# A change to a kernel

A Trainium2 kernel in raw Bass. Each change is traced through the code before it is run; then its result is given, and at the end why.

## The inputs

The reference program's inputs, by name, type and shape:

~~~text
x: float32 [16, 64, 256]
ctx_1024: float32 [16, 1601, 256]
L0_xattn_Wq: float32 [256, 256]
L0_xattn_bq: float32 [256]
L0_xattn_Wk: float32 [256, 256]
L0_xattn_bk: float32 [256]
L0_xattn_Wv: float32 [256, 256]
L0_xattn_bv: float32 [256]
L0_xattn_Wo: float32 [256, 256]
L0_xattn_bo: float32 [256]
L0_xattn_w1: float32 [64, 3]
L0_xattn_b1: float32 [64]
L0_xattn_w2: float32 [64, 64]
L0_xattn_b2: float32 [64]
L0_xattn_w3: float32 [1, 64]
L0_xattn_b3: float32 [1]
L0_attn_ln_g: float32 [256]
L0_attn_ln_b: float32 [256]
L0_attn_mix_w: float32 [256, 1, 3]
L0_attn_mix_b: float32 [256]
L0_attn_Wi: float32 [256, 256]
L0_attn_bi: float32 [256]
L0_attn_Wsin: float32 [256, 64]
L0_attn_bsin: float32 [64]
L0_attn_Wd: float32 [256, 64]
L0_attn_bd: float32 [64]
L0_attn_Wsel: float32 [256, 64]
L0_attn_bsel: float32 [64]
L0_attn_Wso: float32 [64, 256]
L0_attn_bso: float32 [256]
L0_attn_Wg: float32 [256, 256]
L0_attn_bg: float32 [256]
L0_attn_Wout: float32 [256, 256]
L0_attn_bout: float32 [256]
L0_ffn_w_gate: float32 [704, 256]
L0_ffn_w_up: float32 [704, 256]
L0_ffn_w_down: float32 [256, 704]
~~~

## The kernel

This version passes the check below. Parts that the changes do not touch are left out, as marked.

~~~python
from contextlib import ExitStack
import concourse.bass as bass
from concourse import mybir
ALU = mybir.AluOpType
ACT = mybir.ActivationFunctionType
AX = mybir.AxisListType
F32 = mybir.dt.float32
F32R = mybir.dt.float32r
I32 = mybir.dt.int32
P = 128
B = 16
SQ = 64
D = 256
DB = D // P
NTOK = B * SQ
TILES = NTOK // P
H = 16
HD = D // H
SK = 1601
NPAIR = H // 2
PPB = NPAIR // DB
QT4 = H // 4
RT = P // PPB
CH = [(0, 400), (400, 400), (800, 400), (1200, 401)]
NCH = len(CH)
CW = max(w for _, w in CH)
KTILES = (SK + P - 1) // P
KLAST = SK - (KTILES - 1) * P
GW = 4 * P
S1U = NCH * NPAIR
VU = (KTILES + 1) // 2
S2U = VU * PPB
DH = 64
SD = 64
FF = 704
FT = (FF + P - 1) // P
FLAST = FF - (FT - 1) * P
FC = FF // 2
QB = 16
EPS = 1e-5
NPR = 5
VR = D + D // 2
NKF = 2
LOG_T_MAX = 2.302585092994046
LOG_T_MIN = -LOG_T_MAX
STEPS = S1U
HALF = P // 2
def before(u):
    return (u - 3, 0) if u >= 3 else ((S1U - 3, S1U - 2, S1U - 1)[(u + 1) % 3], 1)
PJ_PLAN = [(2, ("k", 4, 0)), (5, ("v", 4, 0)), (7, ("k", 5, 0)), (9, ("v", 5, 0)), (10, ("m",)), (12, ("k", 6, 0)),
           (14, ("v", 6, 0)), (17, ("k", 0, 1)), (19, ("v", 0, 1)), (21, ("k", 1, 1)), (23, ("v", 1, 1)),
           (25, ("k", 2, 1)), (27, ("v", 2, 1)), (29, ("k", 3, 1)), (31, ("v", 3, 1))]
N_M = sum(w[0] == "m" for _, w in PJ_PLAN)
N_OLD = sum(w[0] != "m" and w[-1] == 0 for _, w in PJ_PLAN)
N_NEW = len(PJ_PLAN) - N_M - N_OLD
CTX_AT = {3: (5, 0), 7: (6, 0), 10: (0, 1), 15: (1, 1), 20: (2, 1), 24: (3, 1), 28: (4, 1)}
UNTIL = [(lo + w - 1) // (2 * P) for lo, w in CH]
S2_AT = [14 + v for v in range(S2U)]
STATS_AT = [1, 3, 7, 9]
MLP_AT = {4: 0, 5: 1, 6: 2}
N_MLP = len(MLP_AT)
W_AT, GELU_AT, C_AT = 2, 5, 8
FIN_AT = [12, 13]
COL = {}
for _n, _w in [("bq", 2), ("bk", 2), ("bv", 2), ("b1", 1), ("b2", 1), ("b3", 1), ("ln_g", 2), ("ln_b", 2),
               ("mix_w", 6), ("mix_b", 2), ("bi", 2), ("bsin", 1), ("bd", 1), ("bsel", 1), ("bso", 2), ("bg", 2)]:
    COL[_n] = sum(w for _, w in COL.values()), _w
NCOL = sum(w for _, w in COL.values())
NCST = 4
QN = 10
WQ_CALLS = 6
WT_USES = 9
TL_USES = 15
NCONST, NLATE = 11 + 2 + 16, 8
SC_DIFF, SC_SUMS, SC_VAR, SC_CLIP, SC_N = 2, 5, 15, 16, 22
FIN_PV, FIN_N = 4, 8
SETUP_HALVES = 6
SETUP_MV = SETUP_LN = SETUP_HALVES + 2 * TILES
WQ_SLOT = {0: {6: 0, 12: 1, 18: 2, 24: 3}, 1: {10: 4, 16: 5}}
W_SLOT = {1: {12: 0, 14: 1, 16: 2, 18: 3, 21: 4, 24: 5}, 2: {12: 6, 14: 7, 16: 8}}
T_AT = {"wo": 15, "h_t": 21, "state": 24, "u": 26, "g": 28, "y": 30, "out": 32, "x_t": 41, "gate0": 43, "up0": 46,
        "gate1": 48, "up1": 51, "h_t0": 58, "h_t1": 60, "down": 62}
LN_AT = [17, 19, 34]
QUANT_AT = {LN_AT[2] + 1: (0, range(0, 3)), LN_AT[2] + 2: (0, range(3, 7)), LN_AT[2] + 3: (0, range(7, 10)),
            **{T_AT["up1"] + 2 + i: (1, range(2 * i, 2 * i + 2)) for i in range(5)}}
TD_STEPS = ["x1a", "x1", "bn2", "ag2", "xin", "bn3", "base", "ag3", "h0", "c1g0", "c1g1", "c2g0", "c2g1", "c3g0",
            "c3g1", "dec", "dec2", "drive", "selh", "zero", "scan", "ss", "gg", "y0", "y1", "zm", "zt", "x2a", "x2",
            "bn4", "ag4", "xn4", "gate0", "up0", "gate1", "up1", "outs"]
TD = {n: i for i, n in enumerate(TD_STEPS)}
TD_N = len(TD_STEPS)
TA_STEPS = ["ht0", "ht1", "xst", "dec", "sel", "u0", "u1", "g0", "g1", "xq", "th0", "th1", "hq0", "hq1"]
TA = {n: i for i, n in enumerate(TA_STEPS)}
TA_N = len(TA_STEPS)
class Slot:
    def __init__(self, it, r, b=None):
        self.it, self.r, self.b = it, r, b
        self.first = 1 if b is None else 0
        self.par = r % 2
        self.tail = b is None or b >= 3
    def lin(self, k, c=0):
        return self.it * (2 * k) + (2 * k * self.first + k * self.r + c)
    def tile(self, k, c=0):
        return self.it * k + (c - k + k * self.first)
    def prev(self):
        if self.b is None:
            return Slot(self.it, self.r - 1)
        return Slot((self.b - 2) // 2, 1 + (self.b - 2) % 2, self.b - 1)
    def unit(self, step, lag):
        return (self, step - lag) if step >= lag else (self.prev(), STEPS + step - lag)
    def second(self, step, lag):
        at, s = (step - lag, self)
        if at < S2_AT[0]:
            at, s = STEPS + at, self.prev()
        return s, (S2_AT.index(at) if at in S2_AT else S2U)
    def td(self, name):
        return self.tile(TD_N, 1 if name is None else TD[name] + 2)
    def ta(self, name):
        return self.tile(TA_N, TA[name] + 1)
    def tl(self, use):
        return self.tile(TL_USES, use + 1)
    def qc(self, call):
        return self.tile(2 * QN, QN * (WQ_CALLS + call + 1))
    def q32(self, off):
        return self.it * 128 + 128 * ((self.r + off) // 2 + 1 + self.first)
    def loads(self, w, off):
        return self.it * (16 * VU) + 16 * (VU * self.first + (VU * (self.r + off) + w) // 2 + 1)
    def context_at(self, step):
        return step in CTX_AT and self.has(*((-1, B - 2) if CTX_AT[step][1] else (0, B - 1)))
    def place(self, w, off):
        return (self.par + off + w) % NKF
    def has(self, lo, hi):
        return self.b is None or lo <= self.b <= hi
    def pj(self, n):
        if self.b is None:
            return self.lin(N_M + N_OLD + N_NEW, N_NEW + N_OLD + N_NEW - (N_M + N_OLD + N_NEW) + n)
        full = N_M + N_OLD + N_NEW
        if self.b == -1:
            return n
        if self.b == 0:
            return N_NEW + n
        if self.b <= B - 1:
            return N_NEW + N_OLD + N_NEW + full * (self.b - 1) + n
        return N_NEW + N_OLD + N_NEW + full * (B - 2) + N_M + N_OLD + n
    def after(self, what):
        return next(use + 1 for _, use, w in self.plan() if w == what)
    def plan(self):
        got = []
        for step, what in PJ_PLAN:
            if what[0] == "m":
                ok = self.has(1, B)
            elif what[-1] == 0:
                ok = self.has(0, B - 1)
            else:
                ok = self.has(-1, B - 2)
            if ok:
                got.append((step, self.pj(len(got)), what))
        return got
def need(eng, sem, value):
    if isinstance(value, int) and value <= 0:
        return
    eng.wait_ge(sem, value)
def run(eng, slot):
    for b in (-1, 0, 1, 2):
        slot(Slot((b - 1) // 2, 1 + (b - 1) % 2, b))
    with eng.bass.Fori(0, B // 2 - 2, engines=(eng.engine,), hint_back_edge=True) as it:
        slot(Slot(it, 1))
        slot(Slot(it, 2))
    for b in range(B - 1, B + 3):
        slot(Slot((b - 1) // 2, 1 + (b - 1) % 2, b))
def build(nc, t, q_dram, out):
    ctx = ExitStack()
    with ctx:
        def sb(name, shape, dt=F32):
            return ctx.enter_context(nc.sbuf_tensor(name, shape, dt))
        def ps(name):
            return ctx.enter_context(nc.psum_tensor(name, [P, 512], F32))
        def sem(name):
            return ctx.enter_context(nc.semaphore(name))
# ... lines 179 to 202 left out
        cr = sb("cr", [P, NKF, 2, DB, 2 * P], F32R)
        kt = [sb(f"kt{i}", [P, DB, SK + 1]) for i in range(2)]
        vt = [sb(f"vt{i}", [P, KTILES * VR]) for i in range(2)]
        xs = xn = vt[0][:, 0:TILES * D].rearrange("p (a b) -> p a b", b=D)
        xnt = vt[1][:, 0:TILES * D].rearrange("p (g n) -> p g n", g=DB)
        def vblocks(i):
            return vt[i][:, :].rearrange("p (k n) -> p k n", n=3 * HD)
        def vhead(i, k, m, g, r, j):
            at = VR * k + 3 * HD * (4 * g + 2 * (r // 2) + j) + HD * (r % 2)
            return vt[i][0:m, at:at + 2 * HD]
        qbd = [sb(f"qbd{i}", [P, DB, P]) for i in range(2)]
        q2bd = sb("q2bd", [P, DB, P])
        sx = sb("sx", [P, DB, P])
        shrow = sb("shrow", [P, DB, P], F32R)
        ones_r = sb("ones_r", [P, P], F32R)
        ering = sb("ering", [P, 3, CW])
        pring = sb("pring", [P, NPR, GW])
# ... lines 220 to 242 left out
        def part(n):
            taken[0] += n
            return late[:, taken[0] - n:taken[0]]
        xt, x1, xin, h0, x2 = (part(D) for _ in range(5))
        xn4, outs = xin, h0
        mixt, ut, gt, zt, xqt = (part(DB * P).rearrange("p (a b) -> p a b", b=P) for _ in range(5))
        rows = part(2 * D).rearrange("p (a b) -> p a b", b=D)
        ht = part(DB * 2 * (SQ + 2)).rearrange("p (g b n) -> p g b n", g=DB, b=2)
        th = part(FC)
        hb = part(FF)
        qa = sb("qa", [P, 3 * D])
        hqt = qa[:, :].rearrange("p (a b) -> p a b", b=P)
        qm = sb("qm", [P, 3 * D])
        sdt = qm[0:SD, :].rearrange("p (a b) -> p a b", b=P)
        qs = sb("qs", [P, 3, 3 * D // QB])
        s1p = [ps(f"s1p{i}") for i in range(3)]
        s2p = [ps(f"s2p{i}") for i in range(2)]
        pvp = ps("pvp")
        pjp = ps("pjp")
        tlp = ps("tlp")
        consts_in = sem("consts_in")
        late_in = sem("late_in")
        xt_in = sem("xt_in")
        ctx_in = [sem(f"ctx_in{i}") for i in range(NKF)]
        ctx_hi, ctx_lo = sem("ctx_hi"), sem("ctx_lo")
        q_out = sem("q_out")
        q_in = [sem(f"q_in{i}") for i in range(2)]
        q_zero = sem("q_zero")
        ht_zero = sem("ht_zero")
        setup = sem("setup")
        setup_act = sem("setup_act")
        setup_pool = sem("setup_pool")
        setup_pe = sem("setup_pe")
        s1_full, s1_max, s1_exp, s1_sum = (sem(n) for n in ("s1_full", "s1_max", "s1_exp", "s1_sum"))
        pj_full, pj_free = sem("pj_full"), sem("pj_free")
        ks_ready = sem("ks_ready")
        mlp_full, mlp_free = sem("mlp_full"), sem("mlp_free")
        sc = sem("sc")
        w_ready, c_ready = (sem(n) for n in ("w_ready", "c_ready"))
        s2_full, s2_exp, pv_done = (sem(n) for n in ("s2_full", "s2_exp", "pv_done"))
        vt_ones = sem("vt_ones")
        fin_c = sem("fin_c")
        qc = sem("qc")
        tl_full = sem("tl_full")
        wt_full, wt_out = sem("wt_full"), sem("wt_out")
        td = sem("td")
        tg = sem("tg")
        ta = sem("ta")
        out_done = sem("out_done")
        def col(name, k=0, n=P):
            return cols[0:n, COL[name][0] + k:COL[name][0] + k + 1]
        block = ctx.enter_context(nc.Block())
        def span(start, size):
            return slice(start, start + size) if isinstance(start, int) else bass.ds(start, size)
        @block.sync
        def _(sp):
            def rowblocks(name):
                return t[name].rearrange("(c p) n -> p c n", p=P)
            sp.dma_start(xs[:, :, :], rowblocks("x")).then_inc(consts_in, 16)
            for w, n in ((wq, "wq"), (wk, "wk"), (wv, "wv")):
                sp.dma_start(w[:, :, :], rowblocks(n)).then_inc(consts_in, 16)
            for w, n in ((ident, "ident"), (blockmask, "blockmask"), (cols, "cols"),
                         (w2s, "w2"), (w3b, "w3b")):
                sp.dma_start(w[:, :], t[n]).then_inc(consts_in, 16)
            sp.dma_start(w1b[:, :, :], t["w1b"]).then_inc(consts_in, 16)
            sp.dma_start(cst[:, :], t["cst"][:, 0:NCST]).then_inc(consts_in, 16)
            head = t["cst"][:, NCST:NCST + QT4 * H].rearrange("p (g i h) -> p g i h", g=DB, i=2)
            for i in range(2):
                half = slice(HALF * i, HALF * i + HALF)
                sp.dma_start(hmask[half, :, :], head[half, :, i, :]).then_inc(consts_in, 16)
            order = t["wo"].rearrange("(g n a i e) d -> g i a e n d", g=DB, n=2, a=2, i=2)
            bias = t["cols"].rearrange("(n a i e) m -> i a e n m", n=2, a=2, i=2)
            for q in range(8):
                g, i, a = q // 4, q // 2 % 2, q % 2
                rows_ = slice(HD * q, HD * q + HD)
                lo = COL["bv"][0]
                sp.dma_start(wo[rows_, :, :], order[g, i, a, :, :, :]).then_inc(consts_in, 16)
                sp.dma_start(bvs[rows_, :, :], bias[i, a, :, :, lo:lo + DB]).then_inc(consts_in, 16)
            def load_context(w, place, batch):
                lo = 2 * P * w
                n = min(2 * P, SK - lo)
                sp.dma_start(stage[:, place, :, 0:n], t["ctx"][batch, :, lo:lo + n]
                             .rearrange("a (c p) k -> p (a c) k", p=P)).then_inc(ctx_in[place], 16)
            for w in range(NKF):
                load_context(w, w, slice(0, 1))
            sp.wait_ge(setup_act, 8)
            sp.dma_start(q_dram.rearrange("(g p) n -> p g n", p=P), qt).then_inc(q_out, 16)
            sp.wait_ge(q_out, 16)
            def load_queries(par, start):
                src = q_dram[:, span(start, SQ)].rearrange("(g r d) n -> r d g n", g=DB, d=HD)
                for r in range(2 * PPB):
                    i = r % 2
                    sp.dma_start(qbd[par][HD * r:HD * r + HD, :, SQ * i:SQ * i + SQ], src[r, :, :, :]
                                 ).then_inc(q_in[par], 16)
            sp.wait_ge(q_zero, 1)
            load_queries(0, 0)
            def slot(s):
                if s.tail and s.r == 1:
                    need(sp, wt_out, WT_USES)
                    need(sp, td, s.td(None))
                    sp.dma_start(xt[:, :], t["x"][span(s.tile(P), P), :]).then_inc(xt_in, 16)
                for w in range(VU):
                    if s.b is None or -1 <= s.b <= B - 2:
                        if w == 1 and s.has(0, B - 2):
                            if s.has(1, B):
                                need(sp, sc, s.lin(SC_N, 0))
                            load_queries(1 - s.par, s.lin(SQ, SQ))
                        if s.b != -1 or w >= NKF:
                            need(sp, ctx_lo, s.lin(VU, VU + w - 1))
                            load_context(w, s.place(w, 1), span(s.lin(1, 1), 1))
                    if w == VU - 2 and s.tail and s.r == 2:
                        need(sp, td, s.td("outs"))
                        sp.dma_start(out[span(s.tile(P), P), :], outs[:, :]).then_inc(out_done, 16)
# ... lines 356 to 362 left out
                if s.b == 2:
                    sp.wait_ge(wt_out, WT_USES)
                    sp.dma_start(rows[:, :, :], t["rows"]).then_inc(out_done, 16)
            run(sp, slot)
            sp.wait_ge(out_done, 16 * TILES + 16)
        @block.tensor
        def _(pe):
            pe.wait_ge(consts_in, 16 * NCONST)
            banks = [s1p[0], s1p[1], s1p[2], s2p[0]]
            for k in range(4):
                g, half = k % 2, k // 2
                pe.wait_ge(setup, SETUP_LN + 4 * (half + 1))
                for j in range(4):
                    mm = nc.tensor.transpose(banks[k][:, P * j:P * j + P], xn[:, 4 * half + j, P * g:P * g + P],
                                             ident[:, :])
                mm.then_inc(setup_pe, 1)
            for k in range(4):
                g, half = k % 2, k // 2
                pe.wait_ge(setup_act, 4)
                for d in range(DB):
                    mm = nc.tensor.matmul(banks[k][:, :], wq[:, d, P * g:P * g + P],
                                          xnt[:, d, 512 * half:512 * half + 512], start=(d == 0), stop=(d == DB - 1))
                mm.then_inc(setup_pe, 1)
            pe.wait_ge(setup_act, 8)
            pe.wait_ge(setup, SETUP_LN + TILES + 4)
            def project(s, use, what):
                need(pe, pj_free, use)
                if what[0] == "m":
                    need(pe, sc, s.lin(SC_N, 0))
                    for g in range(DB):
                        mm = nc.tensor.matmul(pjp[:, P * g:P * g + P], sx[:, g, :], ident[:, :], start=True, stop=True)
                    mm.then_inc(pj_full, 1)
                    return
# ... lines 396 to 399 left out
                if what[0] == "k":
                    n = 2 * P if w < VU - 1 else KLAST + KLAST % 2
                    for g in range(DB):
                        for cp, wp, d in parts:
                            mm = nc.tensor.matmul(pjp[:, 2 * P * g:2 * P * g + n], wkv[:, 0, wp, d, P * g:P * g + P],
                                                  c[:, cp, d, 0:n], start=(cp + wp + d == 0),
                                                  stop=((cp, d) == (1, 1)))
                else:
                    for j in range(min(2, KTILES - 2 * w)):
                        m = P if 2 * w + j < KTILES - 1 else KLAST
                        for cp, wp, d in parts:
                            mm = nc.tensor.matmul(pjp[0:m, D * j:D * j + D], c[:, cp, d, P * j:P * j + m],
                                                  wkv[:, 1, wp, d, :], start=(cp + wp + d == 0),
                                                  stop=((cp, d) == (1, 1)))
                mm.then_inc(pj_full, 1)
            def temperature(s, n):
                need(pe, mlp_free, s.lin(N_MLP, n - N_MLP))
                if n == 0:
                    need(pe, sc, s.lin(SC_N, SC_VAR - SC_N))
                    if s.tail:
                        need(pe, td, s.td(None if s.r == 1 else "x2a"))
                    if s.has(3, 3):
                        pe.wait_ge(wt_out, WT_USES)
                    if s.b == 2:
                        pe.wait_ge(wt_out, len(W_SLOT[1]))
                    for f in range(3):
                        mm = nc.tensor.matmul(tlp[0:DH, 0:H], w1m[:, f, :], fm[:, f, :, :].rearrange("p i h -> p (i h)"),
                                              start=(f == 0), stop=(f == 2))
                elif n == 1:
                    mm = nc.tensor.matmul(tlp[:, 0:H], w2s[:, :], hid[:, 0, :], start=True, stop=True)
                else:
                    mm = nc.tensor.matmul(tlp[:, 0:H], w3b[:, :], hid[:, 1, :], start=True, stop=True)
                mm.then_inc(mlp_full, 1)
            def scores(s, u):
                c, p = u // NPAIR, u % NPAIR
                g, r = p // PPB, p % PPB
                lo, w = CH[c]
                if u == 0:
                    need(pe, q_in[s.par], s.q32(0))
                if u == (NCH - 1) * NPAIR:
                    need(pe, ks_ready, s.lin(1, 1))
                was, back = before(u)
                need(pe, s1_exp, s.lin(S1U, was + 1 - S1U * back))
                w += c == NCH - 1
                rows = slice(RT * r, RT * r + RT)
                nc.tensor.matmul(s1p[u % 3][:, 0:w], qbd[s.par][rows, g, :], kt[s.par][rows, g, lo:lo + w],
                                 start=True, stop=True).then_inc(s1_full, 1)
            def unit2(v):
                k = 2 * (v // PPB)
                return k, (S2_AT[v] + 2) % PPB, [min(P, SK - P * (k + i)) for i in range(min(2, KTILES - k))]
            def scores2(s, units):
                for v in units:
                    k, r, ms = unit2(v)
                    rows = slice(RT * r, RT * r + RT)
                    if v == 0:
                        need(pe, pj_free, s.after(("m",)))
                    need(pe, s2_exp, s.lin(S2U, v - 1 - S2U))
                    n = len(ms)
                    nc.tensor.matmul(s2p[v % 2][0:ms[0], 0:DB * P * n], ones_r[rows, 0:ms[0]],
                                     shrow[rows, :, :].unsqueeze(1).to_broadcast([RT, n, DB, P]),
                                     start=True, stop=False, skip_group_check=True)
                for i in range(len(unit2(units[0])[2])):
                    for g in range(DB):
                        for v in units:
                            k, r, ms = unit2(v)
                            rows = slice(RT * r, RT * r + RT)
                            lo = P * (k + i)
                            at = P * (DB * i + g)
                            mm = nc.tensor.matmul(s2p[v % 2][0:ms[i], at:at + P],
                                                  kt[1 - s.par][rows, g, lo:lo + ms[i]], q2bd[rows, g, :],
                                                  start=False, stop=True, skip_group_check=True)
                            if i == len(ms) - 1 and g == DB - 1:
                                mm.then_inc(s2_full, 1)
            def values(s, v):
                k, r, ms = unit2(v)
                if v == 0:
                    need(pe, vt_ones, 2)
                    need(pe, fin_c, s.lin(FIN_N, FIN_PV - 2 * FIN_N))
                need(pe, s2_exp, s.lin(S2U, v + 1 - S2U))
                for i in range(len(ms)):
                    for g in range(DB):
                        for j in range(2):
                            q = 2 * g + j
                            at = P * (DB * i + g) + SQ * j
                            mm = nc.tensor.matmul(pvp[32 * q:32 * q + 32, SQ * r:SQ * r + SQ],
                                                  vhead(1 - s.par, k + i, ms[i], g, r, j),
                                                  pring[0:ms[i], v % NPR, at:at + SQ],
                                                  start=(v == 0 and i == 0), stop=(k + i == KTILES - 1),
                                                  skip_group_check=True)
                mm.then_inc(pv_done, 1)
            def weights(s, use):
                pe.wait_ge(mlp_free, s.lin(N_MLP, 0))
                if use == 0:
                    pe.wait_ge(late_in, 16 * NLATE)
                if use < 6:
                    raw = (gate_raw, up_raw)[use // 3]
                    pe.wait_ge(qc, QN * (2 * (use // 3) + (1 if use % 3 == 0 else 2)))
                    need(pe, wt_out, use)
                    k = use % 3
                    for d in range(DB):
                        for j in range(2):
                            mm = nc.tensor.transpose(tlp[:, 2 * P * d + P * j:2 * P * d + P * j + P],
                                                     raw[:, 2 * k + j, P * d:P * d + P], ident[:, :])
                else:
# ... lines 504 to 506 left out
                    for j in range(2):
                        m = min(P, FF - P * (2 * k + j))
                        for d in range(DB):
                            mm = nc.tensor.transpose(tlp[0:m, D * j + P * d:D * j + P * d + P],
                                                     down_raw[:, d, P * (2 * k + j):P * (2 * k + j) + m], ident[:, :])
                mm.then_inc(wt_full, 1)
            def tail(s, pos):
                def blocks(w, rhs):
                    for g in range(DB):
                        for d in range(DB):
                            last = nc.tensor.matmul(tlp[:, P * g:P * g + P], w[:, d, P * g:P * g + P], rhs[:, d, :],
                                                    start=(d == 0), stop=(d == DB - 1))
                    return last
                if pos == T_AT["wo"]:
                    need(pe, fin_c, s.lin(FIN_N, -FIN_N))
                    pe.wait_ge(wt_out, WT_USES)
                    need(pe, td, s.td(None))
                    if s.has(1, B):
                        need(pe, mlp_free, s.lin(N_MLP, 0))
                    for g in range(DB):
                        mm = nc.tensor.matmul(tlp[:, 0:D], attnt[:, g, :], wo[:, g, :], start=(g == 0),
                                              stop=(g == DB - 1))
                elif pos == T_AT["h_t"]:
                    need(pe, td, s.td("h0"))
                    for g in range(DB):
                        mm = nc.tensor.transpose(tlp[:, P * g:P * g + P], h0[:, P * g:P * g + P], ident[:, :])
                elif pos == T_AT["state"]:
                    need(pe, td, s.td("c3g1"))
                    need(pe, ta, s.ta("ht1"))
                    for k in range(3):
                        for d in range(DB):
                            mm = nc.tensor.matmul(tlp[0:SD, P * k:P * k + P], wst[:, k, d, :], mixt[:, d, :],
                                                  start=(d == 0), stop=(d == DB - 1))
                elif pos == T_AT["u"]:
# ... lines 541 to 545 left out
                elif pos == T_AT["y"]:
                    need(pe, ta, s.ta("g1"))
                    need(pe, td, s.td("ss"))
                    for g in range(DB):
                        mm = nc.tensor.matmul(tlp[:, P * g:P * g + P], wso[:, P * g:P * g + P], sdt[:, 5, :],
                                              start=True, stop=True)
                elif pos == T_AT["out"]:
                    need(pe, td, s.td("zt"))
                    for g in range(DB):
                        mm = nc.tensor.matmul(tlp[:, 0:D], zt[:, g, :], wout[:, g, :], start=(g == 0),
                                              stop=(g == DB - 1))
                elif pos == T_AT["x_t"]:
                    need(pe, qc, s.qc(0))
                    if s.has(1, B):
                        need(pe, mlp_free, s.lin(N_MLP, 0))
                    for g in range(DB):
                        mm = nc.tensor.transpose(tlp[:, P * g:P * g + P], xn4[:, P * g:P * g + P], ident[:, :])
                elif pos in (T_AT["gate0"], T_AT["gate1"]):
                    c = 0 if pos == T_AT["gate0"] else 1
                    if c == 0:
                        need(pe, ta, s.ta("xq"))
                    else:
                        need(pe, td, s.td("up0"))
                    for d in range(DB):
                        mm = nc.tensor.matmul(tlp[:, 0:FC], xqt[:, d, :], gate_t[:, d, FC * c:FC * c + FC],
                                              start=(d == 0), stop=(d == DB - 1))
                elif pos in (T_AT["up0"], T_AT["up1"]):
                    c = 0 if pos == T_AT["up0"] else 1
                    need(pe, td, s.td(("gate0", "gate1")[c]))
                    for d in range(DB):
                        mm = nc.tensor.matmul(tlp[:, 0:FC], xqt[:, d, :], up_t[:, d, FC * c:FC * c + FC],
                                              start=(d == 0), stop=(d == DB - 1))
                elif pos in (T_AT["h_t0"], T_AT["h_t1"]):
                    c = 0 if pos == T_AT["h_t0"] else 1
                    if c == 0:
                        need(pe, qc, s.qc(1))
                    else:
                        need(pe, ta, s.ta("hq0"))
                    for j in range(4 if c == 0 else 2):
                        k = 4 * c + j
                        m = P if k < FT - 1 else FLAST
                        mm = nc.tensor.transpose(tlp[0:m, P * j:P * j + P], hb[:, P * k:P * k + m], ident[:, :])
                elif pos == T_AT["down"]:
                    need(pe, ta, s.ta("hq1"))
                    for k in range(FT):
                        m = P if k < FT - 1 else FLAST
                        mm = nc.tensor.matmul(tlp[:, 0:D], hqt[0:m, k, :], down_t[0:m, k, :], start=(k == 0),
                                              stop=(k == FT - 1))
                else:
                    return
                mm.then_inc(tl_full, 1)
            def slot(s):
                plan = {step: (use, what) for step, use, what in s.plan()}
                for step in range(STEPS):
                    if step % 2 == 0:
                        if s.has(0, B - 1):
                            scores(s, step)
                            scores(s, step + 1)
                        s_, v = s.second(step, 0)
                        if s_.has(1, B) and v < S2U:
                            scores2(s_, (v, v + 1))
                        if step in MLP_AT and s.has(1, B):
                            temperature(s, MLP_AT[step])
                        s_, v = s.second(step, 2)
                        if s_.has(1, B) and v < S2U:
                            values(s_, v)
                            values(s_, v + 1)
                    if step in plan:
                        project(s, *plan[step])
                    if step % 2 == 1 and step in MLP_AT and s.has(1, B):
                        temperature(s, MLP_AT[step])
                    if s.b in W_SLOT and step in W_SLOT[s.b]:
                        weights(s, W_SLOT[s.b][step])
                    if s.tail:
                        tail(s, step + STEPS * (s.r - 1))
            run(pe, slot)
        @block.scalar
        def _(act):
            banks = [s1p[0], s1p[1], s1p[2], s2p[0]]
            for k in range(4):
                g, half = k % 2, k // 2
                act.wait_ge(setup_pe, k + 1)
                nc.scalar.activation(xnt[:, g, 512 * half:512 * half + 512], banks[k][:, :],
                                     ACT.Identity).then_inc(setup_act, 1)
            act.wait_ge(setup, SETUP_HALVES)
            for k in range(4):
                g, half = k % 2, k // 2
                act.wait_ge(setup_pe, 4 + k + 1)
                nc.scalar.activation(qt[:, g, 512 * half:512 * half + 512], banks[k][:, :], ACT.Identity,
                                     bias=halves[:, 4 + g:5 + g], scale=0.25).then_inc(setup_act, 1)
            def project(s, use, what):
                if what[0] == "v":
                    return
                need(act, pj_full, use + 1)
                if what[0] == "m":
                    nc.scalar.activation(shrow[:, :, :].rearrange("p a b -> p (a b)"), pjp[:, 0:DB * P],
                                         ACT.Identity).then_inc(pj_free, 1)
                    return
                _, w, off = what
                m = 2 * P if w < VU - 1 else KLAST
                if w == 0:
                    need(act, ks_ready, s.lin(1, 1))
                lo = 2 * P * w
                for g in range(DB):
                    mm = nc.scalar.activation(kt[(s.par + off) % 2][:, g, lo:lo + m], pjp[:, 2 * P * g:2 * P * g + m],
                                              ACT.Identity, bias=col("bk", g), accum_out=ksum[:, g, w:w + 1])
                mm.then_inc(pj_free, 1)
            def gelu(s, n):
                need(act, mlp_full, s.lin(N_MLP, n + 1 - N_MLP))
                nc.scalar.activation(hid[:, n, :], tlp[0:DH, 0:H], ACT.Gelu,
                                     bias=col("b1" if n == 0 else "b2", 0, DH)).then_inc(mlp_free, 1)
            def split_context(s, w, off):
                need(act, ctx_in[s.place(w, off)], s.loads(w, off))
                if w < NKF:
                    need(act, pj_full, s.after(("v", VU + w - NKF, 0)) if s.has(0, B) else 0)
                elif ("v", w - NKF, off) in [what for _, _, what in s.plan()]:
                    need(act, pj_full, s.after(("v", w - NKF, off)))
                else:
                    need(act, pj_full, s.prev().after(("v", w - NKF, 1)))
                nc.scalar.activation(cr[:, s.place(w, off), 0, :, :], stage[:, s.place(w, off), :, :],
                                     ACT.Identity).then_inc(ctx_hi, 1)
            def exp1(s, u):
                c, p = u // NPAIR, u % NPAIR
                w = CH[c][1]
                need(act, s1_max, s.lin(S1U, u + 1))
                was, back = before(u)
                need(act, s1_sum, s.lin(S1U, was + 1 - S1U * back))
                nc.scalar.activation(ering[:, u % 3, 0:w], s1p[u % 3][:, 0:w], ACT.Exp,
                                     bias=negm[s.par][:, p, c:c + 1]).then_inc(s1_exp, 1)
            def exp2(s, v):
                k = v // PPB
                m, n = (P, GW) if k < VU - 1 else (KLAST, GW // 2)
                need(act, s2_full, s.lin(S2U, v + 1 - S2U))
                last = v - NPR if v >= NPR else S2U - 1 - (S2U - 1 - v) % NPR - S2U
                need(act, pv_done, s.lin(S2U, last + 1 - S2U))
                nc.scalar.activation(pring[0:m, v % NPR, 0:n], s2p[v % 2][0:m, 0:n], ACT.Exp).then_inc(s2_exp, 1)
            def weights(use):
                act.wait_ge(wt_full, use + 1)
                if use < 6:
                    dst = (gate_t, up_t)[use // 3]
                    lo = 2 * P * (use % 3)
                    w = min(2 * P, FF - lo)
                    nc.scalar.activation(dst[:, :, lo:lo + w],
                                         tlp[:, :].rearrange("p (d n) -> p d n", d=DB)[:, :, 0:w],
                                         ACT.Identity).then_inc(wt_out, 1)
# ... lines 691 to 737 left out
            def slot(s):
                plan = {step: (use, what) for step, use, what in s.plan()}
                for step in range(STEPS):
                    if s.has(1, B) and step == W_AT:
                        need(act, sc, s.lin(SC_N, SC_DIFF - SC_N))
                        nc.scalar.activation(st[:, 1, :, :], st[:, 0, :, :], ACT.Exp).then_inc(w_ready, 1)
                    if s.has(1, B) and step == GELU_AT + 1:
                        gelu(s, 1)
                    if s.has(1, B) and step == C_AT:
                        need(act, sc, s.lin(SC_N, SC_CLIP - SC_N))
                        nc.scalar.activation(lt[:, 2, :], lt[:, 1, :], ACT.Exp, scale=-1.0).then_inc(c_ready, 1)
                    s_, v = s.second(step, 1)
                    if s_.has(1, B) and v < S2U:
                        exp2(s_, v)
                    s_, u = s.unit(step, 1)
                    if s_.has(0, B - 1):
                        exp1(s_, u)
                    s_, at = s.unit(step, 1)
                    uses = {step_: (use, what) for step_, use, what in s_.plan() if what[0] in ("k", "m")}
                    if at in uses:
                        project(s_, *uses[at])
                    if s.context_at(step):
                        split_context(s, *CTX_AT[step])
                    if s.b in W_SLOT and step - 1 in W_SLOT[s.b]:
                        weights(W_SLOT[s.b][step - 1])
                    if s.tail:
                        tail(s, step + STEPS * (s.r - 1))
                    if s.has(1, B) and step == GELU_AT:
                        gelu(s, 0)
            run(act, slot)
        @block.gpsimd
        def _(pool):
# ... lines 770 to 776 left out
            def slot(s):
                for step in range(STEPS):
# ... lines 779 to 785 left out
                    if s.tail and pos in LN_AT:
# ... lines 787 to 790 left out
                        need(pool, tg, s.tile(6, 2 * n + 1))
# ... lines 792 to 795 left out
        def _(dve):
            class Chain:
                def __init__(self, sem_, base):
                    self.sem, self.base, self.n = sem_, base, 0
                def __call__(self, ins, wait=True):
                    ins.then_inc(self.sem, 1)
                    self.n += 1
                    if wait:
                        dve.wait_ge(self.sem, self.base + self.n)
# ... lines 805 to 807 left out
            for i in range(2):
                zero = nc.vector.memset(qbd[i][:, :, :], 0.0)
            zero.then_inc(q_zero, 1)
            dve.wait_ge(consts_in, 16 * NCONST)
            c(nc.vector.tensor_scalar(ones_r[:, :], ident[:, :], 0.0, 1.0, ALU.mult, ALU.add), False)
            c(nc.vector.tensor_scalar(halves[:, 0:2], cols[:, COL["bd"][0]:COL["bd"][0] + 2], 0.5, None, ALU.mult), False)
            c(nc.vector.tensor_scalar(halves[:, 2:4], cols[:, COL["bg"][0]:COL["bg"][0] + 2], 0.5, None, ALU.mult), False)
            c(nc.vector.tensor_scalar(halves[:, 4:6], cols[:, COL["bq"][0]:COL["bq"][0] + 2], 0.25, None, ALU.mult), False)
            for g in range(DB):
                half = slice(HALF * g, HALF * g + HALF)
                c(nc.vector.tensor_copy(bvp[half, :], bvs[half, :, g]), False)
            assert c.n == SETUP_HALVES
# ... lines 820 to 838 left out
            def quantize(v, nb, idx, ops=range(QN)):
# ... lines 840 to 843 left out
                def wide(x):
                    return x.unsqueeze(2).to_broadcast([P, nb, QB])
                for op in ops:
                    if op > 0:
                        dve.wait_ge(qc, idx + op)
                    if op == 0:
                        ins = nc.vector.tensor_reduce(am, v, AX.X, ALU.max, apply_absolute_value=True)
                    elif op == 1:
                        ins = nc.vector.tensor_scalar(scale, am, 1.0 / 6.0, 1e-12, ALU.mult, ALU.max)
# ... lines 853 to 870 left out
            def blocks16(v):
                return v.rearrange("p (a b) -> p a b", b=QB)
            def weights(call):
                if call == 0:
                    dve.wait_ge(late_in, 16 * NLATE)
                else:
                    dve.wait_ge(qc, QN * call)
                if call < 4:
                    raw = (gate_raw, up_raw)[call // 2]
                    k = 3 * (call % 2)
                    v = raw[:, k:k + 3, :].rearrange("p a b -> p (a b)")
                else:
                    v = down_raw[:, call - 4, :]
                quantize(blocks16(v), v.shape[1] // QB, QN * call)
            def maxima(s, u):
                ch, p = u // NPAIR, u % NPAIR
                w = CH[ch][1]
                need(dve, s1_full, s.lin(S1U, u + 1))
                if ch == NCH - 1:
                    nc.vector.tensor_copy(feat[s.par][:, 0, p:p + 1], s1p[u % 3][:, w:w + 1])
                nc.vector.tensor_reduce(negm[s.par][:, p, ch:ch + 1], s1p[u % 3][:, 0:w], AX.X, ALU.max,
                                        negate=True).then_inc(s1_max, 1)
            def sums(s, u):
                ch, p = u // NPAIR, u % NPAIR
                need(dve, s1_exp, s.lin(S1U, u + 1))
                nc.vector.bn_stats(est[:, p, ch, :], ering[:, u % 3, 0:CH[ch][1]]).then_inc(s1_sum, 1)
            def statistics(s, part):
                par = 1 - s.par
                f, nm = feat[par], negm[par]
                count, mean, dev = (est[:, :, :, k::3] for k in range(3))
                def wide(x):
                    return x.unsqueeze(2).to_broadcast([P, NPAIR, NCH])
                def twice(x):
                    return x.unsqueeze(3).to_broadcast([P, NPAIR, NCH, 2])
# ... lines 905 to 942 left out
                elif part == 3:
# ... lines 944 to 953 left out
                    c(nc.vector.scalar_tensor_tensor(
                        out=sx[:, :, 0::RT], in0=f[:, 1, :].rearrange("p (g r) -> p g r", g=DB), scalar=2.0,
                        in1=r8[:, 1, :].rearrange("p (g r) -> p g r", g=DB), op0=ALU.mult, op1=ALU.mult), False)
                    need(dve, s2_full, s.lin(S2U, -S2U))
                    c(nc.vector.scalar_tensor_tensor(out=q2bd[:, :, :], in0=qbd[par][:, :, :], scalar=2.0,
                                                     in1=ccol[:, :].unsqueeze(2).to_broadcast([P, DB, P]),
                                                     op0=ALU.mult, op1=ALU.mult), False)
                    assert SC_CLIP + c.n == SC_N
            def project(s, use, what):
                if what[0] == "v":
                    _, w, off = what
                    need(dve, pj_full, use + 1)
                    n = PPB * min(2, KTILES - 2 * w)
                    m = P if w < VU - 1 else KLAST
                    nc.vector.tensor_copy(
                        vblocks((s.par + off) % 2)[0:m, 4 * PPB * w:4 * PPB * w + 2 * n, :]
                        .rearrange("p (k i) (a e) -> p k i a e", i=2, a=3)[:, :, :, 0::2, :],
                        pjp[0:m, 0:n * 4 * HD].rearrange("p (k a i e) -> p k i a e", a=2, i=2, e=HD)
                        ).then_inc(pj_free, 1)
                elif what[0:2] == ("k", VU - 1):
                    need(dve, pj_free, use + 1)
                    nc.vector.tensor_reduce(kt[(s.par + what[-1]) % 2][:, :, SK], ksum[:, :, :], AX.X,
                                            ALU.add).then_inc(ks_ready, 1)
            def finish(s, part):
                if part == 1:
                    return divide(s)
                c = Chain(fin_c, s.lin(FIN_N, -2 * FIN_N))
                pv = pvp[:, 0:2 * P].rearrange("p (g i q) -> p g i q", g=DB, i=2)
                need(dve, pv_done, s.lin(S2U, -S2U))
                c(nc.vector.tensor_scalar(fin[:, 0, :, :], pv[:, :, 1, :], cst[:, 2:3], None, ALU.mult), False)
                c(nc.vector.tensor_scalar(fin[:, 1, :, :], pv[:, :, 0, :], cst[:, 2:3], None, ALU.mult))
# ... lines 985 to 989 left out
            def divide(s):
                c = Chain(fin_c, s.lin(FIN_N, FIN_PV - 2 * FIN_N))
                c(nc.vector.stream_shuffle(fin[:, 2, :, :], fin[:, 0, :, :], [(r + HD) % 32 for r in range(32)]))
                c(nc.vector.reciprocal(fin[:, 2, :, :], fin[:, 2, :, :]))
                c(nc.vector.tensor_tensor(fin[:, 1, :, :], fin[:, 1, :, :], fin[:, 2, :, :], ALU.mult))
                bv = bvp[:, :].unsqueeze(2).to_broadcast([P, DB, SQ])
                c(nc.vector.tensor_tensor(attnt[:, :, SQ * s.par:SQ * s.par + SQ], fin[:, 1, :, :], bv, ALU.add), False)
                assert FIN_PV + c.n == FIN_N
            def tail(s, pos):
                def chain(first):
                    return Chain(td, s.tile(TD_N, TD[first] + 1))
                if pos == T_AT["wo"] + 1:
                    need(dve, tl_full, s.tl(0))
                    need(dve, xt_in, s.tile(16, 16))
                    need(dve, out_done, s.tile(16, 16))
                    c = chain("x1a")
                    c(nc.vector.tensor_tensor(x1[:, :], tlp[:, 0:D], xt[:, :], ALU.add))
                    c(nc.vector.tensor_tensor(x1[:, :], x1[:, :], rows[:, 0, :], ALU.add))
                    c(nc.vector.bn_stats(bns[:, 0, :], x1[:, :]))
                    nc.vector.memset(idle[:, :], 0.0)
                    c(nc.vector.bn_aggr(mv[:, 0, :], bns[:, 0, :]), False)
                elif pos == LN_AT[0] + 1:
                    need(dve, tg, s.tile(6, 2))
# ... lines 1013 to 1018 left out
                elif pos == LN_AT[1] + 1:
                    need(dve, tg, s.tile(6, 4))
# ... lines 1021 to 1073 left out
                elif pos == LN_AT[2] + 1:
                    need(dve, tg, s.tile(6, 6))
# ... lines 1076 to 1095 left out
                if pos in QUANT_AT:
# ... lines 1097 to 1100 left out
                    quantize(blocks16(v[:, :]), v.shape[1] // QB, s.tile(2 * QN, QN * (WQ_CALLS + call)), ops)
# ... lines 1102 to 1133 left out
def kernel(**inputs):
# ... lines 1135 to 1139 left out
    t = {n: nc.dram_tensor(f"in_{n}", a.shape, mybir.dt.from_np(a.dtype), kind="ExternalInput").ap()
         for n, a in arrays.items()}
    q_dram = nc.dram_tensor("q_dram", (D, NTOK), F32, kind="Internal").ap()
    out = nc.dram_tensor("out_y", (NTOK, D), F32, kind="ExternalOutput").ap()
# ... lines 1144 to 1149 left out
    def c(a):
        return np.ascontiguousarray(a)
    def column(a):
        a = a.reshape(-1)
        if a.size == 1:
            return np.broadcast_to(a.reshape(1, 1), (P, 1))
        if a.size < P:
            return np.concatenate([a, np.zeros(P - a.size, a.dtype)]).reshape(P, 1)
        return a.reshape(-1, P).T
# ... lines 1159 to 1189 left out
~~~

## The check

Each version is built for the chip and then run in the instruction-level simulator with its race detector on. The run must end, and the outputs must be finite and agree with the reference within bounds. A version can fail by a data race, a semaphore race, a deadlock, NaN or inf, wrong values, a read of memory that it has not written, or a refusal by the build. The simulator fills memory that was never written with NaN and refuses most reads of bytes that still belong to an earlier tile.

## Change 1, to the kernel above

~~~diff
--- before.py
+++ after.py
@@ -61,6 +61,7 @@
 N_MLP = len(MLP_AT)
 W_AT, GELU_AT, C_AT = 2, 5, 8
 FIN_AT = [12, 13]
+FILL_AT, FILL_ROWS_AT, N_FILL = (2, 4), (10, 12), 8
 COL = {}
 for _n, _w in [("bq", 2), ("bk", 2), ("bv", 2), ("b1", 1), ("b2", 1), ("b3", 1), ("ln_g", 2), ("ln_b", 2),
                ("mix_w", 6), ("mix_b", 2), ("bi", 2), ("bsin", 1), ("bd", 1), ("bsel", 1), ("bso", 2), ("bg", 2)]:
@@ -282,6 +283,7 @@
         s2_full, s2_exp, pv_done = (sem(n) for n in ("s2_full", "s2_exp", "pv_done"))
         vt_ones = sem("vt_ones")
         fin_c = sem("fin_c")
+        filled = sem("filled")
         qc = sem("qc")
         tl_full = sem("tl_full")
         wt_full, wt_out = sem("wt_full"), sem("wt_out")
@@ -447,12 +449,29 @@
             def unit2(v):
                 k = 2 * (v // PPB)
                 return k, (S2_AT[v] + 2) % PPB, [min(P, SK - P * (k + i)) for i in range(min(2, KTILES - k))]
-            def scores2(s, units):
+            def fill():
+                for _ in range(N_FILL):
+                    nc.tensor.matmul(pvp[:, DB * P:2 * DB * P], ones_r[:, :], shrow[:, :, :], start=False, stop=True,
+                                     skip_group_check=True)
+            def fill_rows(s, u):
+                if u == FILL_ROWS_AT[-1]:
+                    need(pe, s2_exp, s.lin(S2U, -S2U))
+                for i in range(2):
+                    r = (u + 2 + (i if u == FILL_ROWS_AT[-1] else 0)) % PPB
+                    rows = slice(RT * r, RT * r + RT)
+                    dst = s2p[i][:, 0:DB * P] if u == FILL_ROWS_AT[-1] else pvp[:, DB * P:2 * DB * P]
+                    nc.tensor.matmul(dst, qbd[s.par][rows, 0, :], kt[s.par][rows, 0, 0:DB * P],
+                                     start=u == FILL_ROWS_AT[-1], stop=True, skip_group_check=True).then_inc(filled, 1)
+            def scores2(s, units, fills=False):
                 for v in units:
                     k, r, ms = unit2(v)
+                    if fills and v % 2 == 1:
+                        fill()
                     rows = slice(RT * r, RT * r + RT)
                     if v == 0:
                         need(pe, pj_free, s.after(("m",)))
+                    if v == 0 and s.has(2, B - 1):
+                        need(pe, filled, s.lin(4, 0))
                     need(pe, s2_exp, s.lin(S2U, v - 1 - S2U))
                     n = len(ms)
                     nc.tensor.matmul(s2p[v % 2][0:ms[0], 0:DB * P * n], ones_r[rows, 0:ms[0]],
@@ -601,9 +620,11 @@
                         if s.has(0, B - 1):
                             scores(s, step)
                             scores(s, step + 1)
+                            if step in FILL_ROWS_AT and s.has(2, B - 1):
+                                fill_rows(s, step)
                         s_, v = s.second(step, 0)
                         if s_.has(1, B) and v < S2U:
-                            scores2(s_, (v, v + 1))
+                            scores2(s_, (v, v + 1), step in FILL_AT)
                         if step in MLP_AT and s.has(1, B):
                             temperature(s, MLP_AT[step])
                         s_, v = s.second(step, 2)
~~~

### Trace

1. The diff, hunk by hunk.
 - Constants: `FILL_AT = (2, 4)`, `FILL_ROWS_AT = (10, 12)`, `N_FILL = 8`.
 - Semaphore: a new one, `filled`.
 - `fill()`: eight matmuls into `pvp[:, 256:512]` from `ones_r` and `shrow`, no increment.
 - `fill_rows`: two 32-row matmuls from `qbd[s.par]` and `kt[s.par]`, into `pvp[:, 256:512]` at step 10 and into `s2p[0]`, `s2p[1]` at step 12, each with `.then_inc(filled, 1)`; at step 12 a wait on `s2_exp` comes first.
 - `scores2`: a `fills` flag, and at `v == 0` a wait `need(pe, filled, s.lin(4, 0))` when `s.has(2, B - 1)`.
 - TensorE `slot`: calls `fill_rows` after the two `scores`, and passes `step in FILL_AT`.

2. Constants needed for the tracing. `SK = 1601` gives `KTILES = 13`, `VU = 7`, `PPB = 4`, `S2U = 28`, `STEPS = S1U = 32`. `S2_AT` is 14..41. So units 0..17 of a slot run at steps 14..31 and units 18..27 run at steps 0..9 of the next slot. `second(2, 0)` gives the previous slot with v = 20; `second(4, 0)` gives v = 22; `second(14, 0)` gives the current slot with v = 0.

3. `fill()` and the has-written bits. Does writing the upper half of `pvp` disturb the sums in columns 0..255? Values write `SQ * r .. SQ * r + 63` with r from 0 to 3, which is columns 0..255. `fill` uses `start=False`, so it clears nothing. The Trainium skill's PSUM page says a matmul without `first_mm` sets bits only on its own columns, here 256..511. Unit 0 of values starts all four quadrants and clears the bank's bits, so the first fill matmul after it overwrites and the later ones add finite numbers. `finish` reads `pvp[:, 0:2 * P]` only. The sums stay intact.

4. `fill()` and bank conflicts. Can the VectorE read in `finish` meet a fill in the same bank? `finish` belongs to step 12 and waits for `pv_done` at `lin(S2U, -S2U)`, which needs units 26 and 27, issued by TensorE at step 10 after the step-10 `fill_rows`. That page also says matmuls complete in program order, so those fills are done by then. The next fill into `pvp` is at step 2 of the next slot, after values of unit 0 at step 16 waited on `fin_c` at `FIN_PV`. The VectorE reads of `pvp` lie between the two waits; the lines of `finish` left out are not needed for the two printed reads.

5. `shrow` as a fill operand. Who rewrites it? ScalarE, in `project` for `"m"`, after `pj_full` of the matmul TensorE issues at step 10. The fills at steps 2 and 4 precede that matmul in order, so their reads are over. Both operands are F32R, as in the existing seed matmul, and 256 output columns fit half a bank.

6. `fill_rows` operands and row tiles. At step 10 both trips take r = (10 + 2) % 4 = 0, rows 0..31, into `pvp`; the values that follow have 65 rows from partition 0, so they share row group 0. At step 12 r = 2 goes to `s2p[0]` and r = 3 to `s2p[1]`, beside `scores(12)` at r = 0 in `s1p[0]` and `scores(13)` at r = 1 in `s1p[1]`: four banks, four row tiles. `qbd[s.par]` and `kt[s.par]` columns 0..255 were already used by `scores` of chunk 0 in this slot. The `s2_exp` wait for `lin(28, -28)` ensures ScalarE has left both `s2p` banks. At step 14 unit 0 uses r = 0 in `s2p[0]`, while the fill there used r = 2; that different-row-tile pair is what the `filled` wait is meant to separate.

7. The value awaited on `filled`. What does `s.lin(4, 0)` give, compared with the increments? `lin` is `it * 2k + (2k * first + k * r + c)`. `run` makes slot b with `Slot((b - 1) // 2, 1 + (b - 1) % 2, b)`.
 - b = 0: it = -1, r = 2, so lin(4, 0) = -8 + 8 = 0.
 - b = 1: it = 0, r = 1, so 4.
 - b = 2: it = 0, r = 2, first = 0, so 8.
 - First loop trip, it = 0, r = 1, first = 1: 8 + 4 = 12, which is b = 3.
 So the value is 4b.

8. The increments. `fill_rows` runs only where `step in FILL_ROWS_AT and s.has(2, B - 1)`. Slots -1, 0 and 1 have explicit b and fail `has(2, 15)`. Slot 2 is the first: step 10 gives 2 and step 12 gives 2, in all 4. After slot b the total is 4(b - 1): 4 after b = 2, 8 after b = 3, 56 after b = 15. The `.then_inc(filled, 1)` is inside `for i in range(2)`, on each matmul, so there is no second count. No other printed line raises `filled`.

9. Is the wait really reached in slot 2? At step 14, `second(14, 0)` returns slot 2 with v = 0; `s_.has(1, B)` holds; `scores2(s_, (0, 1), False)` runs; for v = 0 `s.has(2, B - 1)` holds and `need` gets 8, positive, so `wait_ge(filled, 8)` is issued. The semaphore holds 4. The only instructions that could raise it are in slot 3 and later slots on the same TensorE queue, behind this wait. TensorE therefore stops for good.

10. Does the rest drain past it? ScalarE needs `s2_full` for slot 2's unit 0 and then stalls, VectorE stalls on `s1_full` and `pv_done`, and the sync queue cannot reach the final `out_done`. Nothing frees TensorE.

11. Earlier faults in slot 2? Step 12's wait for `s2_exp >= 28` is met, since slot 1's exponentials of units 26 and 27 come from score matmuls issued at step 8. Steps 2, 4 and 10 have no new waits. Steps 3 to 6 give no race or bad read ahead of step 14.

12. Weighing. The off-by-one-slot count, 8 awaited against 4 produced, holds on every schedule, and nothing found comes before it. The forecast is that the run hangs in slot 2 at TensorE's wait on `filled`.

Verdict before the run: it deadlocks (chance of passing: 3 in 100).

### Result

The version deadlocked.

~~~text
DeadlockException: Deadlock detected!
simulate(): machine quiescent with 21 timeline(s) still parked — deadlock:
  core 0 I-1681: parked on SemWait { wait: SyncWait { sync_type: semaphore, id: 133, ant_name: Some("filled"), wait_mode: sem_ge_imm, wait_value: Some(8), wait_reg: None }, receive_overhead_ns: 12 }
  core 0 I-174: parked on SemWait { wait: SyncWait { sync_type: semaphore, id: 106, ant_name: Some("ctx_lo"), wait_mode: sem_ge_imm, wait_value: Some(23), wait_reg: None }, receive_overhead_ns: 0 }
  core 0 I-5776: parked on SemWait { wait: SyncWait { sync_type: semaphore, id: 128, ant_name: Some("s2_full"), wait_mode: sem_ge_imm, wait_value: Some(29), wait_reg: None }, receive_overhead_ns: 4 }
  core 0 I-7226: parked on SemWait { wait: SyncWait { sync_type: semaphore, id: 105, ant_name: Some("ctx_hi"), wait_mode: sem_ge_imm, wait_value: Some(23), wait_reg: None }, receive_overhead_ns: 35 }
  core 0 I-8002: parked on SemWait { wait: SyncWait { sync_type: semaphore, id: 120, ant_name: Some("pj_full"), wait_mode: sem_ge_imm, wait_value: Some(44), wait_reg: None }, receive_overhead_ns: 7 }
[cut]
~~~

## Trying a fix

Steps 7 to 9 found it: I-1681 parked on `filled` with wait_value 8 is slot 2's `s.lin(4, 0)`, against 4 produced. Slot b has produced 4(b - 1) by step 14, so the wait needs `s.lin(4, -4)`.

~~~diff
--- before.py
+++ after.py
@@ -472,5 +472,5 @@
                         need(pe, pj_free, s.after(("m",)))
                     if v == 0 and s.has(2, B - 1):
-                        need(pe, filled, s.lin(4, 0))
+                        need(pe, filled, s.lin(4, -4))
                     need(pe, s2_exp, s.lin(S2U, v - 1 - S2U))
                     n = len(ms)
~~~

The wait becomes 4 in slot 2, 8 in slot 3 and 56 in slot 15, exactly the increments issued through step 12 of each slot. It still covers both `s2p` fills before units 0 and 1. Later increments follow the wait on the same queue. The remaining risk is a fault the hang hid: the step-10 matmuls of 32 rows share `pvp` with values of other row counts, and some VectorE lines are left out. That weighs little against a pass. Chance of passing: 87 in 100.

The patched version passed the check.

The run confirms the count: each slot's wait is now met by its own row fills. The patch cures the fault and gives up no fill and no overlap that the change intended. Because the run ended without a report, the feared conflict in `pvp` did not appear under this check; the patched version was not run on a chip.

## Why change 1 failed

An awaited count must not exceed what can be raised without passing the wait itself. This comes from the code's arithmetic and the in-order TensorE queue. Before the change no `filled` wait stood there, nor any row fill that needed one. A chip would hang too: the Trainium skill's page on debugging hangs lists an unsatisfiable semaphore wait as a cause of kernel hangs (not run).

The trace in hindsight. The forecast was right, and by the true cause, which steps 7 to 9 decided. Step 10's "ScalarE needs `s2_full` for slot 2's unit 0" matches the parked value 29. One detail of step 10 is likely false, as VectorE's slot loop is left out: "VectorE stalls on `s1_full` and `pv_done`". The wait parked on `pj_full` at 44 fits its `project` for `("v", 6, 0)`, use 43 in slot 2, whose matmuls TensorE issues at step 14 behind the stopped wait; ScalarE is already parked on `s2_full`. Step 4 set aside left-out lines of `finish` and argued from the printed reads alone. The patched version keeps every fill and changes only the awaited count, so the doubts of steps 3 to 6 about has-written bits, the `pvp` bank, `shrow` and row tiles produced no failure in the simulator.

To carry over. When a new semaphore is raised only in some slots, compute the awaited value in the first slot that waits and count the increments that can come without passing the wait: those issued before it on its own queue, and those of other queues that do not depend on it. An index formula that also counts earlier slots without increments can ask for too much.
